# Reordering the mid-iteration work of a five-engine attention and FFN pipeline: the bank schedule, the split Q/K drain, and the placement of normalization

A Trainium2 kernel in raw Bass, reviewed for correctness before it was run.

## The reference

~~~python
import numpy as np
import jax
import jax.numpy as jnp
def _softmax(x, axis=-1):
    return jax.nn.softmax(x, axis=axis)
def _gelu(x):
    return jax.nn.gelu(x, approximate=True)
def _silu(x):
    return jax.nn.silu(x)
def _sigmoid(x):
    return jax.nn.sigmoid(x)
def _layernorm(x, axis=-1, eps=1e-05):
    m = jnp.mean(x, axis=axis, keepdims=True)
    v = jnp.var(x, axis=axis, keepdims=True)
    return (x - m) / jnp.sqrt(v + eps)
def _scatter_add(tgt, idx, src, axis=0):
    return tgt.at[idx].add(src)
def _segment_sum(src, seg, n):
    return jax.ops.segment_sum(src, seg, n)
kernel_name = 'mk_flamingo_gated_d1_seqx_r8_a9c8e6'
def setup_inputs(seed: int=0):
    np.random.seed(seed)
    _w = jnp.asarray
    def _rec_inputs():
        import jax
        import jax.numpy as jnp
        _rk = jax.random.key(seed)
        x = -0.0003929 + 0.9999 * jax.random.normal(jax.random.fold_in(_rk, 1), (16, 128, 256), jnp.float32)
        _lenS = 128 - jax.random.randint(jax.random.fold_in(_rk, 7), (16,), 0, max(1, 128 // 4) + 1, jnp.int32)
        _lenS2 = 128 - jax.random.randint(jax.random.fold_in(_rk, 8), (16,), 0, max(1, 128 // 4) + 1, jnp.int32)
        _ctx_2048P = jax.random.normal(jax.random.fold_in(_rk, 11), (16, 16, 256), jnp.float32)
        _ctx_2048c = jax.random.dirichlet(jax.random.fold_in(_rk, 511), 0.3 * jnp.ones((16,), jnp.float32), (16, 128))
        _ctx_2048t = jnp.einsum('bsk,bkd->bsd', _ctx_2048c, _ctx_2048P)
        _ctx_2048t = _ctx_2048t * jax.lax.rsqrt(jnp.mean(jnp.square(_ctx_2048t)) + 1e-12) * 0.953939
        ctx_2048 = -0.000514642 + 1.00011 * (_ctx_2048t + 0.3 * jax.random.normal(jax.random.fold_in(_rk, 611), (16, 128, 256), jnp.float32))
        _g = jax.random.normal(jax.random.fold_in(_rk, 9001), (2, 1), jnp.float32)
        _g = jnp.sign(_g) * jnp.maximum(jnp.abs(_g), 1.0) + (_g == 0) * 1.0
        g_xattn = _g[0]
        g_ffn = _g[1]
        return (x, ctx_2048, g_xattn, g_ffn)
    x, ctx_2048, g_xattn, g_ffn = _rec_inputs()
    def _L0_xattn_setup():
        import jax, jax.numpy as jnp
        import numpy as np
        DIM = 256
        NHEADS = 32
        HEAD_DIM = DIM // NHEADS
        EPS = 1e-06
        def _rmsnorm(t):
            return t * jax.lax.rsqrt(jnp.mean(t * t, axis=-1, keepdims=True) + EPS)
        key = jax.random.key(seed)
        kx, kc, kq, kk, kv = jax.random.split(key, 5)
        x = jax.random.normal(kx, (2, 512, DIM), dtype=jnp.float32)
        context = jax.random.normal(kc, (2, 64, DIM), dtype=jnp.float32)
        std = 0.02
        Wq = jax.random.normal(kq, (DIM, DIM), dtype=jnp.float32) * std
        Wk = jax.random.normal(kk, (DIM, DIM), dtype=jnp.float32) * std
        Wv = jax.random.normal(kv, (DIM, DIM), dtype=jnp.float32) * std
        return {'x': x, 'context': context, 'Wq': Wq, 'Wk': Wk, 'Wv': Wv}
    _L0_xattn_all = _L0_xattn_setup()
    _L0_xattn_in = {k: v for k, v in _L0_xattn_all.items() if k in ('Wq', 'Wk', 'Wv')}
    del _L0_xattn_all
    def _L0_ffn_setup():
        import jax, jax.numpy as jnp
        import numpy as np
        DIM = 256
        HID = 704
        ZERO_POINT = 128.0
        def _qlinear(x, wq, scale):
            W = (wq.astype(jnp.float32) - ZERO_POINT) * scale[:, None]
            return jnp.einsum('bsd,hd->bsh', x, W)
        key = jax.random.key(seed)
        ks = jax.random.split(key, 7)
        B, S = (4, 256)
        sg = jax.random.uniform(ks[1], (HID,)) * (0.02 / np.sqrt(DIM)) + 0.0001
        su = jax.random.uniform(ks[3], (HID,)) * (0.02 / np.sqrt(DIM)) + 0.0001
        sd = jax.random.uniform(ks[5], (DIM,)) * (0.02 / np.sqrt(HID)) + 0.0001
        return {'x': jax.random.normal(ks[0], (B, S, DIM), dtype=jnp.float32), 'wq_gate': jax.random.randint(ks[2], (HID, DIM), 0, 32, dtype=jnp.int32), 's_gate': sg, 'wq_up': jax.random.randint(ks[4], (HID, DIM), 0, 32, dtype=jnp.int32), 's_up': su, 'wq_down': jax.random.randint(ks[6], (DIM, HID), 0, 32, dtype=jnp.int32), 's_down': sd}
    _L0_ffn_all = _L0_ffn_setup()
    _L0_ffn_in = {k: v for k, v in _L0_ffn_all.items() if k in ('wq_gate', 's_gate', 'wq_up', 's_up', 'wq_down', 's_down')}
    del _L0_ffn_all
    return {'x': x, 'ctx_2048': ctx_2048, 'g_xattn': g_xattn, 'g_ffn': g_ffn, 'L0_xattn_Wq': _L0_xattn_in['Wq'], 'L0_xattn_Wk': _L0_xattn_in['Wk'], 'L0_xattn_Wv': _L0_xattn_in['Wv'], 'L0_ffn_wq_gate': _L0_ffn_in['wq_gate'], 'L0_ffn_s_gate': _L0_ffn_in['s_gate'], 'L0_ffn_wq_up': _L0_ffn_in['wq_up'], 'L0_ffn_s_up': _L0_ffn_in['s_up'], 'L0_ffn_wq_down': _L0_ffn_in['wq_down'], 'L0_ffn_s_down': _L0_ffn_in['s_down']}
def reference(x, ctx_2048, g_xattn, g_ffn, L0_xattn_Wq, L0_xattn_Wk, L0_xattn_Wv, L0_ffn_wq_gate, L0_ffn_s_gate, L0_ffn_wq_up, L0_ffn_s_up, L0_ffn_wq_down, L0_ffn_s_down):
    import jax
    import jax.numpy as jnp
    def _L0_xattn_ref(x, context, Wq, Wk, Wv):
        import jax, jax.numpy as jnp
        import numpy as np
        DIM = 256
        NHEADS = 32
        HEAD_DIM = DIM // NHEADS
        EPS = 1e-06
        def _rmsnorm(t):
            return t * jax.lax.rsqrt(jnp.mean(t * t, axis=-1, keepdims=True) + EPS)
        b, n, _ = x.shape
        m = context.shape[1]
        q = x @ Wq.T
        k_raw = context @ Wk.T
        v_raw = context @ Wv.T
        q = q.reshape(b, n, NHEADS, HEAD_DIM).transpose(0, 2, 1, 3)
        kv = jnp.concatenate([k_raw, v_raw], axis=-1)
        kv = kv.reshape(b, m, NHEADS, HEAD_DIM, 2)
        k = kv[..., 0].transpose(0, 2, 1, 3)
        v = kv[..., 1].transpose(0, 2, 1, 3)
        q = _rmsnorm(q)
        k = _rmsnorm(k)
        scale = HEAD_DIM ** (-0.5)
        scores = jnp.einsum('bhnd,bhmd->bhnm', q, k) * scale
        attn = jax.nn.softmax(scores, axis=-1)
        out = jnp.einsum('bhnm,bhmd->bhnd', attn, v)
        return out.transpose(0, 2, 1, 3).reshape(b, n, NHEADS * HEAD_DIM)
    def _L0_ffn_ref(x, wq_gate, s_gate, wq_up, s_up, wq_down, s_down):
        import jax, jax.numpy as jnp
        import numpy as np
        DIM = 256
        HID = 704
        ZERO_POINT = 128.0
        def _qlinear(x, wq, scale):
            W = (wq.astype(jnp.float32) - ZERO_POINT) * scale[:, None]
            return jnp.einsum('bsd,hd->bsh', x, W)
        gate = _qlinear(x, wq_gate, s_gate)
        gate = jax.nn.silu(gate)
        up = _qlinear(x, wq_up, s_up)
        return _qlinear(gate * up, wq_down, s_down)
    x = x + jnp.tanh(g_xattn[0]) * _L0_xattn_ref(_layernorm(x, axis=-1), ctx_2048, L0_xattn_Wq, L0_xattn_Wk, L0_xattn_Wv)
    x = x + jnp.tanh(g_ffn[0]) * _L0_ffn_ref(_layernorm(x, axis=-1), L0_ffn_wq_gate, L0_ffn_s_gate, L0_ffn_wq_up, L0_ffn_s_up, L0_ffn_wq_down, L0_ffn_s_down)
    return x
_drawn_inputs = setup_inputs
def setup_inputs(seed=0):
    import zlib
    import numpy as np
    out = dict(_drawn_inputs(seed))
    spreads = {}
    factors = {'L0_ffn_s_gate': 8.0, 'L0_ffn_s_up': 8.0, 'L0_ffn_s_down': 8.0}
    for name, (base, spread) in spreads.items():
        noise = np.random.default_rng([zlib.crc32(name.encode()), seed]).standard_normal(out[name].shape)
        drawn = base * np.exp(spread * noise) if base else spread * noise
        out[name] = jnp.asarray(drawn.astype(out[name].dtype))
    for name, factor in factors.items():
        out[name] = (out[name] * factor).astype(out[name].dtype)
    return out
~~~

## The kernel before

This version passed the check below.

Parts that the change does not touch are left out, as marked.

~~~python
from contextlib import ExitStack
import concourse.bass as bass
from concourse import mybir
ALU = mybir.AluOpType
ACT = mybir.ActivationFunctionType
AX = mybir.AxisListType
F32 = mybir.dt.float32
F32R = mybir.dt.float32r
F16 = mybir.dt.float16
I32 = mybir.dt.int32
P = 128
HD = 8
LN_EPS = 1e-5
RMS_EPS = 1e-6
ZERO_POINT = 128.0
MID_SCALE = 0.375 ** 0.2
NEWTON_EXCESS = 0.001
START_SCALE = (0.5 * MID_SCALE / (1 - NEWTON_EXCESS)) ** (1 / 3)
START_BITS = 1593900416.0
ROOT_STEPS = 7
UNIT = 64.0
F32R_INTEGERS = 4096.0
BLOCK = 32
SLOTW = HD + 1
HEADS_PER_OCTET = 8
LOOP = True
def build_program(nc, x, ctx, g_xattn, g_ffn, Wq, Wk, Wv, wq_gate, s_gate, wq_up, s_up, wq_down, s_down, out):
    B, S, D = x.shape
    HID = wq_gate.shape[0]
    H = D // HD
    KC = D // P
    NJ = -(-HID // P)
    LAST = HID - (NJ - 1) * P
    PAIRS = B // 2
    OCTETS = H // HEADS_PER_OCTET
    GROUPS = H // 4
    TOK = 2 * S
    assert S == P and D == 2 * P and H == 32 and B % 2 == 0 and NJ == 6
    def rows(j):
        return P if j < NJ - 1 else LAST
    def place(n):
        region, i, quadrant = (n // 12, n % 12 // 4, n % 4) if n < 24 else (2, (n - 24) // 4, n % 4)
        head = 12 * region + 3 * quadrant + i if region < 2 else 24 + 2 * quadrant + i
        return head, region, quadrant, i
    TASKS = ["turn0", "ffn3", "ffn4", "out0", "stackq0", "stackk0", "qk0", "v0", "ffn5", "y0",
             "turn1", "turn2", "y1", "out1", "stackq1", "stackk1", "qk1", "v1", "ffn0", "ffn1", "ffn2"]
    PREP = {"ffn3": 0, "ffn4": 1, "ffn5": 2, "y0": 3, "turn2": 4, "y1": 5, "ffn0": 6, "ffn1": 7, "ffn2": 8}
    NBANK = 3
    def exists(p, task):
        if task in PREP and p == 0:
            return True
        if task in ("ffn3", "ffn4", "ffn5", "y0", "y1"):
            return 0 <= p - 2 < PAIRS
        if task in ("turn2", "ffn0", "ffn1", "ffn2"):
            return 0 <= p - 1 < PAIRS
        b = 2 * p + int(task[-1])
        ahead = {"out": -1, "sta": 1, "v": 1, "v0": 1, "v1": 1, "tur": 2, "qk0": 2, "qk1": 2}[task[:3]]
        return 0 <= b + ahead < B
    FIRST, FIRST_STEADY, LAST_STEADY = -1, 2, PAIRS - 3
    def use(p, task):
        pos = TASKS.index(task)
        q = p if isinstance(p, int) else FIRST_STEADY
        n = sum(exists(i, t) for i in range(FIRST, q + 1) for k, t in enumerate(TASKS)
                if k % NBANK == pos % NBANK and (i < q or k <= pos))
        return pos % NBANK, n if isinstance(p, int) else n + len(TASKS) // NBANK * (p - FIRST_STEADY)
    BATCHES = ((0, 1), (1, 4), (4, B))
    def since(v, least):
        return v >= least if isinstance(v, int) else True
    with ExitStack() as stack:
        def sb(name, shape, dt=F32):
            return stack.enter_context(nc.sbuf_tensor(name, shape, dt))
        def sem(name):
            return stack.enter_context(nc.semaphore(name))
        x_all = sb("x_all", [P, B, D])
        ctx_sb = sb("ctx_sb", [P, 2, D])
        w_raw = sb("w_raw", [P, 3, KC, D])
        w_hi = sb("w_hi", [P, KC, 3 * D], F32R)
        w_lo = sb("w_lo", [P, KC, 3 * D], F32R)
        gu_int = sb("gu_int", [P, 2, NJ, D], I32)
        dn_int = sb("dn_int", [P, KC, HID], I32)
# ... lines 81 to 133 left out
        score_ps = [stack.enter_context(nc.psum_tensor(f"score_ps{i}", [P, HEADS_PER_OCTET, P], F32)) for i in range(2)]
        pv_ps = stack.enter_context(nc.psum_tensor("pv_ps", [P, 512], F32))
        bank = [stack.enter_context(nc.psum_tensor(f"bank{i}", [P, 512], F32)) for i in range(NBANK)]
# ... lines 137 to 159 left out
        prep_lo = sem("prep_lo")
        filled = [sem(f"filled{i}") for i in range(NBANK)]
        drained = [sem(f"drained{i}") for i in range(NBANK)]
        ctx_turned = sem("ctx_turned")
# ... lines 164 to 231 left out
        def _(sp):
# ... lines 233 to 253 left out
            def iteration(p):
                for e in range(2):
# ... lines 256 to 259 left out
                    if has_tile(p, b + 1):
                        n = 1 - e
                        k, m = use(p, f"stackk{e}")
                        sp.wait_ge(drained[k], m)
                        if not since(b, 1):
# ... lines 265 to 288 left out
        def _(pool):
# ... lines 290 to 321 left out
            def add_attention(p, e):
                b = 2 * p + e - 1
                if has_tile(p, b):
                    k, n = use(p, f"out{e}")
                    pool.wait_ge(drained[k], n)
                    nc.gpsimd.tensor_tensor(tile_of(b), tile_of(b), attn[:], ALU.add).then_inc(x1_ready, 1)
            def add_y(p, e):
                done = 2 * (p - 2) + e
                k, n = use(p, f"y{e}")
                pool.wait_ge(drained[k], n)
                nc.gpsimd.tensor_tensor(y_sb[:, e, :], y_sb[:, e, :], down_scale[:], ALU.mult).then_inc(y_scaled, 1)
                pool.wait_ge(y_scaled, done + 1)
                nc.gpsimd.tensor_tensor(tile_of(done), tile_of(done), y_sb[:, e, :], ALU.add).then_inc(result_ready, 1)
            def qk_norm(p, e):
                b = 2 * p + e
                if not has_tile(p, b + 2):
                    return
                pool.wait_ge(root_steps, (ROOT_STEPS + 1) * (b + 3))
                k, m = use(p, f"qk{e}")
                pool.wait_ge(drained[k], m)
                if since(b, -1):
                    pool.wait_ge(qk_lo_ready, b + 2)
                nc.gpsimd.tensor_tensor(qk_unit[:], qk_raw[:], root_y[:, 0:2 * H].unsqueeze(2).to_broadcast([P, 2 * H, HD]),
                                        ALU.mult).then_inc(unit_ready, 1)
            def real(p, task):
                return here(p, task) and not (isinstance(p, int) and p == 0)
            def split_chunks(p, q, chunks):
                if real(p, f"ffn{chunks[0]}"):
                    for j in chunks:
                        split_hidden(p, q, j)
            def iteration(p):
                split_chunks(p, 2, (3, 4))
                add_attention(p, 0)
                split_chunks(p, 2, (5,))
                qk_norm(p, 0)
                split_qk(p, 0)
                if real(p, "y0"):
                    add_y(p, 0)
                    add_y(p, 1)
                add_attention(p, 1)
                split_chunks(p, 1, (0,))
                qk_norm(p, 1)
                split_chunks(p, 1, (1,))
                split_qk(p, 1)
                split_chunks(p, 1, (2,))
            run(pool, iteration)
        @block.scalar
        def _(act):
            for m in range(3):
                act.wait_ge(w_turned, m + 1)
                nc.scalar.copy(w_hi[:, :, m * D:(m + 1) * D],
                               score_ps[m % 2][:, 0:4, :].rearrange("p (k a) n -> p k (a n)", k=KC)
                               ).then_inc(w_hi_ready, 1)
            act.wait_ge(small_loaded, 16 * 7)
            nc.scalar.activation(tanh_gates[:], gates[:], ACT.Tanh).then_inc(tanh_ready, 1)
            def convert_weights():
                act.wait_ge(minus_ready, 1)
                act.wait_ge(ffn_w_loaded, 16 * 5)
                for k in range(2):
                    nc.scalar.activation(gu_raw[:, k, 0:NJ - 1, :], gu_int[:, k, 0:NJ - 1, :], ACT.Identity,
                                         bias=minus_zero_point[:])
                    nc.scalar.activation(gu_raw[0:LAST, k, NJ - 1, :], gu_int[0:LAST, k, NJ - 1, :], ACT.Identity,
                                         bias=minus_zero_point[0:LAST, :])
                nc.scalar.activation(dn_raw[:], dn_int[:], ACT.Identity, bias=minus_zero_point[:]).then_inc(w_converted, 1)
            def exp_octet(p, e, t):
                b = 2 * p + e
                o = OCTETS * b + t
                if not has_tile(p, b):
                    return
                act.wait_ge(scores_ready, o + 1)
                if since(o, 2):
                    act.wait_ge(pv_done, o - 1)
                nc.scalar.activation(probs[:, t % 2, :], score_ps[t % 2][:].rearrange("p h n -> p (h n)"),
                                     ACT.Exp, scale=float(HD) ** 0.5 / UNIT ** 2).then_inc(probs_ready, 1)
            def drain_pv(p, e):
                b = 2 * p + e
                if has_tile(p, b - 1):
                    act.wait_ge(pv_done, OCTETS * b)
                    nc.scalar.copy(o_turned[:, 1 - e, :], pv_ps[:, 0:3 * P]).then_inc(o_turned_ready, 1)
            def drain_v(p, e):
                b = 2 * p + e
                if not has_tile(p, b + 1):
                    return
                n = 1 - e
                k, m = use(p, f"v{e}")
                act.wait_ge(filled[k], m)
                if not since(b, 0):
                    act.wait_ge(v_ready_ones, 1)
                src = bank[k][:, 0:24 * HD].rearrange("p (t i d) -> p t i d", i=3, d=HD)
                nc.scalar.copy(head_view(n, 0), src)
                src = bank[k][:, 24 * HD:D].rearrange("p (t i d) -> p t i d", i=2, d=HD)
                nc.scalar.copy(head_view(n, 1), src).then_inc(drained[k], 1)
            def turn_hi(p, e):
                b = 2 * p + e
                if has_tile(p, b + 2):
                    k, m = use(p, f"turn{e}")
                    act.wait_ge(filled[k], m)
                    nc.scalar.copy(xc_hi[:, e, :, :].rearrange("p a n -> p (a n)"), bank[k][:]).then_inc(xc_hi_ready, 1)
            def stack_keys(p, e):
                b = 2 * p + e
                if has_tile(p, b + 1):
                    k, m = use(p, f"stackk{e}")
                    act.wait_ge(filled[k], m)
                    nc.scalar.copy(k_stack[:, 1 - e, :, :].rearrange("p g n -> p (g n)"),
                                   bank[k][:].bitcast(F16)).then_inc(drained[k], 1)
            def square(p, e):
                b = 2 * p + e
                if has_tile(p, b + 2):
                    k, m = use(p, f"qk{e}")
                    act.wait_ge(filled[k], m)
                    if since(b, -1):
                        act.wait_ge(sums_ready, b + 2)
                    nc.scalar.activation(squares[:], bank[k][:], ACT.Square).then_inc(squares_ready, 1)
                    if since(b, -1):
                        act.wait_ge(unit_ready, b + 2)
                    nc.scalar.copy(qk_raw[:].rearrange("p h d -> p (h d)"), bank[k][:]).then_inc(drained[k], 1)
            def normalize(p, e):
                b = 2 * p + e + 3
                if not has_tile(p, b):
                    return
                if isinstance(b, int):
                    batch = 1 + [b < last for first, last in BATCHES].index(True)
                    act.wait_ge(x_bias_ready, batch)
                    one = slice(b, b + 1)
                else:
                    one = bass.ds(b, 1)
                if since(b, 2):
                    k, m = use(p, "turn0") if e else use(p - 1, "turn1")
                    act.wait_ge(filled[k], m)
                nc.scalar.activation(xn[:, 1 - e, :], tile_of(b), ACT.Identity, bias=x_bias[:, one],
                                     scale=x_root[1][:, one]).then_inc(xn_ready, 1)
            def normalize2(p, e):
                b = 2 * p + e - 1
                if not has_tile(p, b):
                    return
                act.wait_ge(x1_bias_ready, b + 1)
                if since(b, 2):
                    k, m = use(p if e else p - 1, "turn2")
                    act.wait_ge(filled[k], m)
                nc.scalar.activation(x1n[:, 1 - e, :], tile_of(b), ACT.Identity, bias=x1_bias[:], scale=root_y[:, 2 * H:]).then_inc(x1n_ready, 1)
            def drain_y(p, e):
                task = f"y{e}"
                if not here(p, task):
                    return
                k, m = use(p, task)
                if isinstance(p, int) and p == 0:
                    prep(task, k, m)
                    return
                done = 2 * (p - 2) + e
                act.wait_ge(filled[k], m)
                act.wait_ge(result_ready, done + 1)
                nc.scalar.copy(y_sb[:, e, :], bank[k][:, 0:D]).then_inc(drained[k], 1)
            def tanh_chunk(p, q, j):
                task = f"ffn{j}"
                if not here(p, task):
                    return
                k, m = use(p, task)
                if isinstance(p, int) and p == 0:
                    prep(task, k, m)
                    return
                n = NJ * (p - q) + j
                act.wait_ge(filled[k], m)
                if since(n, 2):
                    act.wait_ge(silu2_ready, n - 1)
                r = rows(j)
                nc.scalar.activation(tanh_g[0:r, j % 2, :], bank[k][0:r, 0:TOK], ACT.Tanh,
                                     scale=half_gate[0:r, j:j + 1]).then_inc(tanh_g_ready, 1)
            def prep(task, k, m):
                part = PREP[task]
                act.wait_ge(filled[k], m)
                if part < NJ:
                    nc.scalar.copy(gu_hi[:, part, :, :, 0:rows(part)],
                                   bank[k][:].rearrange("p (a c n) -> p a c n", a=2, c=KC)[:, :, :, 0:rows(part)]
                                   ).then_inc(prep_hi, 1)
                    return
                for a in range(2):
                    j = 2 * (part - NJ) + a
                    last = nc.scalar.copy(dn_hi[0:rows(j), j, :], bank[k][0:rows(j), a * D:(a + 1) * D])
                last.then_inc(prep_hi, 1)
            def turn2_hi(p):
                if not here(p, "turn2"):
                    return
                k, m = use(p, "turn2")
                if isinstance(p, int) and p == 0:
                    prep("turn2", k, m)
                    return
                act.wait_ge(filled[k], m)
                nc.scalar.copy(x2_hi[:].rearrange("p c n -> p (c n)"), bank[k][:]).then_inc(x2_hi_ready, 1)
            def iteration(p):
                first = isinstance(p, int) and p == 0
                if first:
                    act.wait_ge(scale_steps, 2)
                exp_octet(p, 0, 0)
                drain_pv(p, 0)
                turn_hi(p, 0)
                tanh_chunk(p, 2, 3)
                tanh_chunk(p, 2, 4)
                exp_octet(p, 0, 1)
                stack_keys(p, 0)
                square(p, 0)
                exp_octet(p, 0, 2)
                drain_v(p, 0)
                tanh_chunk(p, 2, 5)
                exp_octet(p, 0, 3)
                normalize2(p, 0)
                normalize(p, 0)
                drain_y(p, 0)
                exp_octet(p, 1, 0)
                drain_pv(p, 1)
                turn_hi(p, 1)
                turn2_hi(p)
                drain_y(p, 1)
                exp_octet(p, 1, 1)
                stack_keys(p, 1)
                square(p, 1)
                exp_octet(p, 1, 2)
                drain_v(p, 1)
                tanh_chunk(p, 1, 0)
                exp_octet(p, 1, 3)
                normalize2(p, 1)
                normalize(p, 1)
                if isinstance(p, int) and p == -1:
                    convert_weights()
                tanh_chunk(p, 1, 1)
                tanh_chunk(p, 1, 2)
            normalize(-2, 1)
            run(act, iteration)
        @block.vector
        def _(dve):
            nc.vector.memset(root_in[:], 1.0)
            nc.vector.memset(weight_max[:], 0.0)
            nc.vector.memset(minus_zero_point[:], -ZERO_POINT).then_inc(minus_ready, 1)
            nc.vector.memset(k_masked[:].bitcast(F32), 0.0).then_inc(km_zeroed, 1)
            def root_chain(buffers, cols, count, before, first=1, last=ROOT_STEPS):
                r_in, y, xy, v, q = (b[:, cols] for b in buffers)
                stt = nc.vector.scalar_tensor_tensor
                steps = (
                    lambda: stt(out=xy, in0=r_in, scalar=-1.0, in1=y, op0=ALU.mult, op1=ALU.mult),
                    lambda: stt(out=v, in0=xy, scalar=1.0, in1=y, op0=ALU.mult, op1=ALU.mult),
                    lambda: stt(out=y, in0=v, scalar=3 * START_SCALE ** 2, in1=y, op0=ALU.add, op1=ALU.mult),
                    lambda: stt(out=xy, in0=r_in, scalar=1.0, in1=y, op0=ALU.mult, op1=ALU.mult),
                    lambda: stt(out=v, in0=xy, scalar=1.0, in1=y, op0=ALU.mult, op1=ALU.mult),
                    lambda: stt(out=q, in0=v, scalar=-10 / 3 * MID_SCALE ** 2, in1=v, op0=ALU.add, op1=ALU.mult),
                    lambda: stt(out=y, in0=q, scalar=5 * MID_SCALE ** 4, in1=y, op0=ALU.add, op1=ALU.mult),
                )
                for n in range(first, last + 1):
                    dve.wait_ge(count, before + n)
                    steps[n - 1]().then_inc(count, 1)
            def x_statistics(i):
                first, last = BATCHES[i]
                dve.wait_ge(x_loaded[i], 16)
                for b in range(first, last):
                    nc.vector.bn_stats(x_stats[:, b, :], x_all[:, b, :]).then_inc(x_stats_ready, 1)
                dve.wait_ge(x_stats_ready, last)
                for b in range(first, last):
                    nc.vector.bn_aggr(x_mean_var[:, b, :], x_stats[:, b, :]).then_inc(x_mean_ready, 1)
                dve.wait_ge(x_mean_ready, last)
                nc.vector.tensor_scalar(x_root[0][:, first:last], x_mean_var[:, first:last, 1], LN_EPS, None,
# ... lines 580 to 627 left out
            def turn_lo(p, e):
                b = 2 * p + e
                if has_tile(p, b + 2):
                    k, m = use(p, f"turn{e}")
                    dve.wait_ge(filled[k], m)
                    dve.wait_ge(xc_hi_ready, b + 3)
                    nc.vector.tensor_tensor(xc_lo[:, e, :, :].rearrange("p a n -> p (a n)"), bank[k][:],
                                            xc_hi[:, e, :, :].rearrange("p a n -> p (a n)").bitcast(F32),
                                            ALU.subtract).then_inc(drained[k], 1)
            def sum_squares(p, e):
                b = 2 * p + e
                if has_tile(p, b + 2):
                    dve.wait_ge(squares_ready, b + 3)
                    nc.vector.tensor_reduce(sums[:], squares[:].rearrange("p (h d) -> p h d", d=HD), AX.X,
                                            ALU.add).then_inc(sums_ready, 1)
            def qk_upper(p, e):
                b = 2 * p + e
                if not has_tile(p, b + 2):
                    return
                dve.wait_ge(unit_ready, b + 3)
                if since(b, -1):
                    k, m = use(p, f"stackk{e}")
                    dve.wait_ge(filled[k], m)
                nc.vector.tensor_copy(qk_parts[:, :, 0, :], qk_unit[:]).then_inc(qk_hi_ready, 1)
            def qk_double(p, e):
# ... lines 653 to 657 left out
                W = HD // 2
# ... lines 659 to 661 left out
            def stack_queries(p, e):
                b = 2 * p + e
                if has_tile(p, b + 1):
                    k, m = use(p, f"stackq{e}")
                    dve.wait_ge(filled[k], m)
                    nc.vector.tensor_copy(q_stack[:, 1 - e, :, :].rearrange("p g n -> p (g n)"),
                                          bank[k][:].bitcast(F16)).then_inc(drained[k], 1)
            def out_reciprocal(p, e):
                b = 2 * p + e - 1
                if has_tile(p, b):
                    k, m = use(p, f"out{e}")
                    dve.wait_ge(filled[k], m)
                    nc.vector.reciprocal(inv_den[:], out_slots(k)[:, :, :, HD]).then_inc(inv_den_ready, 1)
            def out_slots(k):
# ... lines 676 to 683 left out
            def out_divide(p, e):
                b = 2 * p + e - 1
                if not has_tile(p, b):
                    return
                k, m = use(p, f"out{e}")
                dve.wait_ge(gated_inv_ready, b + 1)
                if since(b, 1):
# ... lines 691 to 702 left out
            def gate(p, q, j):
                task = f"ffn{j}"
                if not here(p, task):
                    return
                k, m = use(p, task)
                if isinstance(p, int) and p == 0:
                    prep(task, k, m)
# ... lines 710 to 717 left out
            def up(p, q, j):
                task = f"ffn{j}"
                if not here(p, task) or isinstance(p, int) and p == 0:
                    return
                k, m = use(p, task)
                n = NJ * (p - q) + j
                r = rows(j)
# ... lines 725 to 729 left out
            def upper(p, q, j):
                task = f"ffn{j}"
                if not here(p, task) or isinstance(p, int) and p == 0:
                    return
                k, m = use(p, task)
                r = rows(j)
                dve.wait_ge(drained[k], m)
                nc.vector.tensor_copy(h_hi[0:r, j, :], hidden[0:r, j % 2, :]).then_inc(h_hi_ready, 1)
            def prep(task, k, m):
                part = PREP[task]
                dve.wait_ge(filled[k], m)
                dve.wait_ge(prep_hi, part + 1)
                if part < NJ:
# ... lines 743 to 752 left out
            def turn2_lo(p):
                if not here(p, "turn2"):
                    return
                k, m = use(p, "turn2")
                if isinstance(p, int) and p == 0:
                    prep("turn2", k, m)
                    return
                dve.wait_ge(filled[k], m)
                dve.wait_ge(x2_hi_ready, p)
                nc.vector.tensor_tensor(x2_lo[:].rearrange("p c n -> p (c n)"), bank[k][:],
                                        x2_hi[:].rearrange("p c n -> p (c n)").bitcast(F32),
                                        ALU.subtract).then_inc(drained[k], 1)
            def prep_y(p, e):
                if isinstance(p, int) and p == 0:
                    prep(f"y{e}", *use(p, f"y{e}"))
            def scale_setup():
                dve.wait_ge(small_loaded, 16 * 7)
# ... lines 770 to 789 left out
            def iteration(p):
# ... lines 791 to 803 left out
                statistics2(p, 0)
                sum_squares(p, 0)
                root_inputs(p, 0)
                roots(p, 0, 1, 4)
                gate(p, 2, 5)
                roots(p, 0, 5, 5)
                up(p, 2, 5)
                roots(p, 0, 6, 6)
                upper(p, 2, 5)
                roots(p, 0, 7, 7)
                x1_offset(p, 0)
                prep_y(p, 0)
                qk_upper(p, 0)
                if first:
                    widest_weight()
                qk_double(p, 1)
                turn_lo(p, 1)
                turn2_lo(p)
                prep_y(p, 1)
                out_reciprocal(p, 1)
                gate_reciprocal(p, 1)
                out_divide(p, 1)
                stack_queries(p, 1)
                statistics2(p, 1)
                sum_squares(p, 1)
                root_inputs(p, 1)
                roots(p, 1, 1, 5)
                gate(p, 1, 0)
                roots(p, 1, 6, 6)
                up(p, 1, 0)
                roots(p, 1, 7, 7)
                upper(p, 1, 0)
                roots(p, 1, 8, 7)
                x1_offset(p, 1)
                gate(p, 1, 1)
                qk_upper(p, 1)
                up(p, 1, 1)
                gate(p, 1, 2)
                upper(p, 1, 1)
                up(p, 1, 2)
                upper(p, 1, 2)
                if isinstance(p, int) and p == -1:
                    x_statistics(2)
                    scale_setup()
                if first:
                    any_wide_weight()
            run(dve, iteration)
        @block.tensor
        def _(pe):
            pe.wait_ge(ident_ready, 1)
            for m in range(3):
                pe.wait_ge(w_loaded[min(m, 1)], 16 * (1, 2, 2)[m])
                if m == 2:
                    pe.wait_ge(w_lo_ready, 1)
                for k in range(KC):
                    for c in range(KC):
                        last = nc.tensor.transpose(score_ps[m % 2][:, KC * k + c, :], w_raw[:, m, c, k * P:(k + 1) * P], ident[:])
                last.then_inc(w_turned, 1)
            def claim(p, task):
                k, m = use(p, task)
                if since(m, 2):
                    pe.wait_ge(drained[k], m - 1)
                return k
            def scores(p, e, t):
                b = 2 * p + e
                if not has_tile(p, b):
                    return
                o = OCTETS * b + t
                if t == 0:
                    k, m = use(p, "stackq0") if e else use(p - 1, "stackq1")
                    pe.wait_ge(drained[k], m)
                    pe.wait_ge(km_loaded[e], 64 * (p + 1))
# ... lines 876 to 904 left out
            def v_ready_of(p, b, e):
                if e == 0:
                    k, m = use(p - 1, "v1")
                    return drained[k], m
                k, m = use(p, "v0")
                return drained[k], m
            def turn(p, e):
# ... lines 912 to 920 left out
                for c in range(KC):
                    last = nc.tensor.transpose(bank[k][:, c * P:(c + 1) * P], xn[:, e, c * P:(c + 1) * P], ident[:])
                last.then_inc(filled[k], 1)
            def project(dst, tile, source, column):
                n = 0
# ... lines 926 to 931 left out
            def queries_keys(p, e):
                b = 2 * p + e
                if not has_tile(p, b + 2):
                    return
                k = claim(p, f"qk{e}")
                j, m = use(p, f"turn{e}")
                pe.wait_ge(drained[j], m)
                if isinstance(b, int) and b == -2:
                    pe.wait_ge(w_lo_ready, 3)
                project(bank[k][:, 0:D], e, 0, 0)
                project(bank[k][:, D:2 * D], e, 1, 1).then_inc(filled[k], 1)
            def values(p, e):
                b = 2 * p + e
                if not has_tile(p, b + 1):
                    return
                k = claim(p, f"v{e}")
                project(bank[k][:, 0:D], 1 - e, 1, 2).then_inc(filled[k], 1)
            def stacks(p, e):
                b = 2 * p + e
# ... lines 951 to 954 left out
                for name in ("stackq", "stackk"):
# ... lines 956 to 959 left out
                    for g in range(GROUPS):
                        h = 4 * g + (0 if name == "stackq" else H)
                        src = qk_parts[:, h:h + 4, :, :].rearrange("p h a d -> p (h a d)")
                        last = nc.tensor.transpose(dst[:, g * P:(g + 1) * P], src, ident16[:])
                    last.then_inc(filled[k], 1)
            def out_rows(p, e):
                b = 2 * p + e
# ... lines 967 to 970 left out
                for r in range(3):
                    last = nc.tensor.transpose(bank[k][:, r * P:(r + 1) * P], o_turned[:, 1 - e, r * P:(r + 1) * P], ident[:])
                last.then_inc(filled[k], 1)
            def prep(task):
                part = PREP[task]
# ... lines 976 to 983 left out
                else:
                    for a in range(2):
                        j = 2 * (part - NJ) + a
                        for c in range(KC):
                            col = a * D + c * P
                            last = nc.tensor.transpose(bank[k][0:rows(j), col:col + P], dn_raw[:, c, j * P:j * P + rows(j)], ident[:])
                last.then_inc(filled[k], 1)
            def turn2(p):
                if not here(p, "turn2"):
                    return
                if isinstance(p, int) and p == 0:
                    return prep("turn2")
                k = claim(p, "turn2")
                pe.wait_ge(x1n_ready, 2 * p)
                for c in range(KC):
                    for e in range(2):
                        last = nc.tensor.transpose(bank[k][:, c * TOK + e * P:c * TOK + (e + 1) * P], x1n[:, e, c * P:(c + 1) * P], ident[:])
                last.then_inc(filled[k], 1)
            def chunk(p, j, wide_weights):
                task = f"ffn{j}"
                if not here(p, task):
# ... lines 1005 to 1008 left out
                if j == 0:
                    i, m = use(p, "turn2")
                    pe.wait_ge(drained[i], m)
                r = rows(j)
                for a in range(2):
                    n = 0
                    for c in range(KC):
                        for w, xx in products(wide_weights, gu_hi, gu_lo, x2_hi, x2_lo):
                            n += 1
                            last = nc.tensor.matmul(bank[k][0:r, a * TOK:(a + 1) * TOK], w[:, j, a, c, 0:r], xx[:, c, :],
                                                    start=(n == 1), stop=(n == (4 if wide_weights else 2) * KC))
                last.then_inc(filled[k], 1)
            def products(wide_weights, w_upper, w_lower, upper, lower):
                pairs = [(w_upper, upper), (w_upper, lower)]
                return pairs + [(w_lower, upper), (w_lower, lower)] if wide_weights else pairs
            def down(p, e, wide_weights):
                task = f"y{e}"
                if not here(p, task):
                    return
                if isinstance(p, int) and p == 0:
                    return prep(task)
                k = claim(p, task)
                n = 0
                for j in range(NJ):
                    if e == 0 and j >= 3:
                        pe.wait_ge(h_lo_ready, NJ * (p - 2) + j + 1)
                    r = rows(j)
                    for w, hh in products(wide_weights, dn_hi, dn_lo, h_hi, h_lo):
                        n += 1
                        last = nc.tensor.matmul(bank[k][:, 0:D], hh[0:r, j, e * P:(e + 1) * P], w[0:r, j, :],
                                                start=(n == 1), stop=(n == (4 if wide_weights else 2) * NJ))
                last.then_inc(filled[k], 1)
            def iteration(p, wide_weights=False):
                scores(p, 0, 0)
                weigh(p, 0, 0)
                turn(p, 0)
                chunk(p, 3, wide_weights)
                chunk(p, 4, wide_weights)
                scores(p, 0, 1)
                out_rows(p, 0)
                weigh(p, 0, 1)
                stacks(p, 0)
                queries_keys(p, 0)
                scores(p, 0, 2)
                weigh(p, 0, 2)
                values(p, 0)
                chunk(p, 5, wide_weights)
                scores(p, 0, 3)
                weigh(p, 0, 3)
                down(p, 0, wide_weights)
                scores(p, 1, 0)
                weigh(p, 1, 0)
                turn(p, 1)
                turn2(p)
                down(p, 1, wide_weights)
                scores(p, 1, 1)
                out_rows(p, 1)
                weigh(p, 1, 1)
                stacks(p, 1)
                queries_keys(p, 1)
                scores(p, 1, 2)
                weigh(p, 1, 2)
                values(p, 1)
                chunk(p, 0, wide_weights)
                scores(p, 1, 3)
                weigh(p, 1, 3)
                chunk(p, 1, wide_weights)
                chunk(p, 2, wide_weights)
            for p in range(FIRST, 1):
                iteration(p)
            pe.wait_ge(w_max_steps, 4)
            any_wide = pe.alloc_register("any_wide")
            pe.reg_load(any_wide, wide[:])
            with pe.If_ne(any_wide, 0):
                run(pe, lambda p: iteration(p, True), 1)
            with pe.Else():
                run(pe, lambda p: iteration(p, False), 1)
INPUTS = ["x", "ctx_2048", "g_xattn", "g_ffn", "L0_xattn_Wq", "L0_xattn_Wk", "L0_xattn_Wv", "L0_ffn_wq_gate",
          "L0_ffn_s_gate", "L0_ffn_wq_up", "L0_ffn_s_up", "L0_ffn_wq_down", "L0_ffn_s_down"]
def kernel(**inputs):
    import numpy as np
    import concourse.bacc as bacc
    from concourse.bass_utils import run_bass_kernel_spmd
    nc = bacc.Bacc("TRN2", target_bir_lowering=False, num_devices=1)
    arrays, args = {}, []
    for name in INPUTS:
        a = np.ascontiguousarray(inputs[name])
        arrays[f"{name}_dram"] = a
        args.append(nc.dram_tensor(f"{name}_dram", a.shape, mybir.dt.from_np(a.dtype), kind="ExternalInput").ap())
    x = arrays["x_dram"]
    args.append(nc.dram_tensor("out_dram", x.shape, mybir.dt.from_np(x.dtype), kind="ExternalOutput").ap())
    build_program(nc, *args)
    result = run_bass_kernel_spmd(nc, [arrays], core_ids=[0])
    return result.results[0]["out_dram"]
~~~

## The change

The change shortens the critical path inside each half-iteration of the software pipeline. FFN chunks 5 and 0 are issued before the value projections, so their tanh work reaches ScalarE earlier. The Q/K drain is split, so the squares that feed the root chain go out first and the raw copy follows later. The next tile's normalization moves forward, and the Q/K hi/lo split on VectorE and GpSimd is placed ahead of the FFN work for chunks 1 and 2. Bank numbers and semaphore targets follow automatically from the edited `TASKS` list.

~~~diff
--- before.py
+++ after.py
@@ -41,10 +41,10 @@
     def place(n):
         region, i, quadrant = (n // 12, n % 12 // 4, n % 4) if n < 24 else (2, (n - 24) // 4, n % 4)
         head = 12 * region + 3 * quadrant + i if region < 2 else 24 + 2 * quadrant + i
         return head, region, quadrant, i
-    TASKS = ["turn0", "ffn3", "ffn4", "out0", "stackq0", "stackk0", "qk0", "v0", "ffn5", "y0",
-             "turn1", "turn2", "y1", "out1", "stackq1", "stackk1", "qk1", "v1", "ffn0", "ffn1", "ffn2"]
+    TASKS = ["turn0", "ffn3", "ffn4", "out0", "stackq0", "stackk0", "qk0", "ffn5", "v0", "y0",
+             "turn1", "turn2", "y1", "out1", "stackq1", "stackk1", "qk1", "ffn0", "v1", "ffn1", "ffn2"]
     PREP = {"ffn3": 0, "ffn4": 1, "ffn5": 2, "y0": 3, "turn2": 4, "y1": 5, "ffn0": 6, "ffn1": 7, "ffn2": 8}
     NBANK = 3
     def exists(p, task):
         if task in PREP and p == 0:
@@ -360,11 +360,10 @@
                     add_y(p, 1)
                 add_attention(p, 1)
                 split_chunks(p, 1, (0,))
                 qk_norm(p, 1)
-                split_chunks(p, 1, (1,))
                 split_qk(p, 1)
-                split_chunks(p, 1, (2,))
+                split_chunks(p, 1, (1, 2))
             run(pool, iteration)
         @block.scalar
         def _(act):
             for m in range(3):
@@ -431,8 +430,13 @@
                     act.wait_ge(filled[k], m)
                     if since(b, -1):
                         act.wait_ge(sums_ready, b + 2)
                     nc.scalar.activation(squares[:], bank[k][:], ACT.Square).then_inc(squares_ready, 1)
+            def copy_qk(p, e):
+                b = 2 * p + e
+                if has_tile(p, b + 2):
+                    k, m = use(p, f"qk{e}")
+                    act.wait_ge(filled[k], m)
                     if since(b, -1):
                         act.wait_ge(unit_ready, b + 2)
                     nc.scalar.copy(qk_raw[:].rearrange("p h d -> p (h d)"), bank[k][:]).then_inc(drained[k], 1)
             def normalize(p, e):
@@ -516,33 +520,35 @@
                 turn_hi(p, 0)
                 tanh_chunk(p, 2, 3)
                 tanh_chunk(p, 2, 4)
                 exp_octet(p, 0, 1)
+                normalize(p, 0)
                 stack_keys(p, 0)
                 square(p, 0)
                 exp_octet(p, 0, 2)
+                tanh_chunk(p, 2, 5)
+                copy_qk(p, 0)
                 drain_v(p, 0)
-                tanh_chunk(p, 2, 5)
                 exp_octet(p, 0, 3)
                 normalize2(p, 0)
-                normalize(p, 0)
                 drain_y(p, 0)
                 exp_octet(p, 1, 0)
                 drain_pv(p, 1)
                 turn_hi(p, 1)
                 turn2_hi(p)
                 drain_y(p, 1)
                 exp_octet(p, 1, 1)
+                normalize(p, 1)
                 stack_keys(p, 1)
                 square(p, 1)
                 exp_octet(p, 1, 2)
+                tanh_chunk(p, 1, 0)
+                copy_qk(p, 1)
                 drain_v(p, 1)
-                tanh_chunk(p, 1, 0)
                 exp_octet(p, 1, 3)
-                normalize2(p, 1)
-                normalize(p, 1)
                 if isinstance(p, int) and p == -1:
                     convert_weights()
+                normalize2(p, 1)
                 tanh_chunk(p, 1, 1)
                 tanh_chunk(p, 1, 2)
             normalize(-2, 1)
             run(act, iteration)
@@ -834,10 +840,10 @@
                 roots(p, 1, 7, 7)
                 upper(p, 1, 0)
                 roots(p, 1, 8, 7)
                 x1_offset(p, 1)
+                qk_upper(p, 1)
                 gate(p, 1, 1)
-                qk_upper(p, 1)
                 up(p, 1, 1)
                 gate(p, 1, 2)
                 upper(p, 1, 1)
                 up(p, 1, 2)
@@ -1049,11 +1055,11 @@
                 weigh(p, 0, 1)
                 stacks(p, 0)
                 queries_keys(p, 0)
                 scores(p, 0, 2)
+                chunk(p, 5, wide_weights)
                 weigh(p, 0, 2)
                 values(p, 0)
-                chunk(p, 5, wide_weights)
                 scores(p, 0, 3)
                 weigh(p, 0, 3)
                 down(p, 0, wide_weights)
                 scores(p, 1, 0)
@@ -1066,11 +1072,11 @@
                 weigh(p, 1, 1)
                 stacks(p, 1)
                 queries_keys(p, 1)
                 scores(p, 1, 2)
+                chunk(p, 0, wide_weights)
                 weigh(p, 1, 2)
                 values(p, 1)
-                chunk(p, 0, wide_weights)
                 scores(p, 1, 3)
                 weigh(p, 1, 3)
                 chunk(p, 1, wide_weights)
                 chunk(p, 2, wide_weights)
~~~

## The check

The check is the build for the chip, then a run in the instruction-level simulator with its race detector on. The run must end, and the outputs must be finite and agree with the reference within bounds. The ways it can end:

A. it passes
B. a data race: two accesses to the same memory (SBUF, PSUM or DRAM) that nothing orders, a PSUM bank conflict among them
C. a semaphore race: a wait that different increments can meet, or an increment or clear that is not ordered with a wait and can change what the wait sees
D. deadlock or hang: instructions wait on each other for ever, whether the build finds the cycle, the simulator stops, or the run times out
E. NaN or inf turns up in an output or on the way
F. wrong values: finite, but they differ from the reference by more than the check allows
G. a read of memory that was never written or still holds another tile's data, or an access out of bounds
H. the build refuses the kernel: no space, an operand or instruction that the hardware rules do not allow, or a check of the builder such as low-precision accumulation
I. the chip stops the program with an error

## The review, before the run

**PSUM bank rotation (highest risk).** `use` derives bank and count from the position in `TASKS`, so PE issue order must match the list within each bank. After the change the banks are:
- Bank 0: turn0, out0, qk0, y0, y1, stackk1, v1.
- Bank 1: ffn3, stackq0, ffn5, turn1, out1, qk1, ffn1.
- Bank 2: ffn4, stackk0, v0, turn2, stackq1, ffn0, ffn2.

PE `iteration` issues chunk 5 before `values(p, 0)` and chunk 0 before `values(p, 1)`, which agrees. `claim` still waits `drained[k], m - 1`. Fills and drains on one bank therefore alternate strictly, and each `drained` value has one possible increment.

**Symbolic counts.** `use(p - 1, ...)` in the loop subtracts 7, so at p = 2 exactly seven tasks must separate the two uses. Iteration 1 lacks ffn3, ffn4, ffn5, y0 and y1.
- turn1 (position 10): out1, qk1, ffn1, then four in iteration 2, total 7.
- turn2 (11): stackq1, ffn0, ffn2, then four, total 7.
- stackq1 (14): ffn0, ffn2, then five, total 7.
- v1 (now 18, last in bank 0): none, then seven, total 7.

A symbolic `use(p - 1, "stackq0")` would now be wrong, because ffn5 follows it in bank 1. No shown code makes that call.

**Prologue counts at p = -1.** Bank 0 holds turn0, qk0, stackk1, v1. `values(-1, 1)` waits for 3 drains, the third from `stack_keys(-1, 1)`, which ACT runs before `drain_v`. At p = 0, `weigh` and turn0's claim need the fourth, from `drain_v(-1, 1)`. Sound.

**Split of `square` and `copy_qk`.**
- `squares` keeps its `sums_ready` wait and `qk_raw` keeps its `unit_ready` wait.
- The bank is released only by the later copy, on the same in-order engine. The old code relied on the same order.
- ACT now blocks on ffn5 before copying qk0. PE's chunk 5 needs stackq0 drained by DVE, not qk0, so there is no cycle. y0, which does need qk0 drained, comes later on PE.
- In the second half, ffn0 needs stackq1 drained, and ffn1 needs qk1. Both are upstream.

**`normalize` moved up.** It writes `xn[:, 1 - e, :]` after waiting for the last reader, turn1 of p-1 or turn0 of p. Both are already filled at the new place. `xn_ready` increments keep their order. `normalize(-1, 0)` now waits for `x_bias_ready` 2 before `square(-1, 0)`. That would hang if `x_statistics(1)` ran on DVE after `sum_squares`. The visible `iteration` calls only batch 2, and the 13 hidden lines before `statistics2` are just enough for the mirrored first-half calls. `normalize(0, 1)` needs batch 3, which DVE finishes at the end of its iteration -1.

**DVE and Pool order.** `qk_upper(p, 1)` needs `qk_norm(p, 1)`. That needs chunk 0 split, the roots done and qk1 copied, all before it. `split_qk(p, 1)` needs `qk_hi_ready` from that `qk_upper`. Chunks 1 and 2 follow in both queues. `x1_offset(p, 1)` still precedes `qk_upper`, so `normalize2` is not held up. `h_lo_ready` increments stay in chunk order.

**Buffers relying on program order.**
- `x2_hi`/`x2_lo`: chunk 5 still precedes turn2 on PE.
- `h_hi`: ffn0 still follows y1.
- `xc_hi` slots: v0 still precedes turn1, and v1 precedes the next turn0.
- `root_y` and `x1_bias`: `normalize2(p, e)` still precedes the next `square`.
- `qk_parts`: `qk_upper` still waits for `filled` of stackk.

**Prep pass at p = 0.** ACT and DVE both meet parts 0 to 8 in order, so `prep_hi` targets match.

**PSUM sharing.** The Trainium skill's page "PSUM — Partial Sum Buffer" makes any two engines on one bank and quadrant a collision. ACT alone reads the qk and v banks. ffn and turn banks pass from ACT to DVE under semaphores.

**Numerics and shapes.** No arithmetic, dtype or slice changes; ffn5 still uses 64 rows.

Least trusted: the earlier wait for `x_bias_ready` in iteration -1, because its producer's call is not visible.

A 89%, B 3%, C 1%, D 4%, E 0.5%, F 1%, G 0.5%, H 0.5%, I 0.5%

Forecast: A.

## The result

The version failed with a data race.

~~~text
RaceCondition: Single-core race (core 0)
READ(h_lo) without proper synchronization with prior op WRITE(h_lo) which is Pool instruction #144, but this READ is only synchronized with Pool instructions through #143.
Prior Instruction I-492 :  PL TensorTensor wait:S[h_hi_ready]>=45 out=[dt.float32r@h_lo_set+512:[[1536, 128], [1, 256]]] in=[dt.float32@hidden_set:[[512, 128], [1, 256]], dt.float32@h_hi_set+512:[[1536, 128], [1, 256]]] op=AluOpType.subtract  update:S[h_lo_ready]++1
Current Instruction I-5887 :  PE Matmult out=[dt.float32@bank0_set:[[512, 128], [1, 256]]] in=[dt.float32r@dn_hi_set+512:[[1536, 128], [1, 256]], dt.float32r@h_lo_set+512:[[1536, 128], [1, 128]]] start_tensor_calc=False stop_tensor_calc=False tile_size=(128, 128) tile_position=(0, 0) 
~~~

## The repair

A later version passed the same check. Against the failing version:

~~~diff
--- before.py
+++ after.py
@@ -1030,19 +1030,19 @@
             def down(p, e, wide_weights):
                 task = f"y{e}"
                 if not here(p, task):
                     return
                 if isinstance(p, int) and p == 0:
                     return prep(task)
                 k = claim(p, task)
                 n = 0
                 for j in range(NJ):
-                    if e == 0 and j >= 3:
+                    if e == 0:
                         pe.wait_ge(h_lo_ready, NJ * (p - 2) + j + 1)
                     r = rows(j)
                     for w, hh in products(wide_weights, dn_hi, dn_lo, h_hi, h_lo):
                         n += 1
                         last = nc.tensor.matmul(bank[k][:, 0:D], hh[0:r, j, e * P:(e + 1) * P], w[0:r, j, :],
                                                 start=(n == 1), stop=(n == (4 if wide_weights else 2) * NJ))
                 last.then_inc(filled[k], 1)
             def iteration(p, wide_weights=False):
                 scores(p, 0, 0)
~~~

## Why

**Which access.** In `down`, PE waits for the low halves of the hidden tile only under `if e == 0 and j >= 3:`. For j = 0, 1 and 2 nothing waits on `h_lo_ready`. Those reads relied on other waits that happened to imply the Pool writes were done.

The message gives the trip.
- The Pool write waits for `h_hi_ready` >= 45. It writes `h_lo_set+512`, which is j = 2 at 256 elements per chunk. 45 = 6*7 + 2 + 1, so this is chunk 2 of pair 7, the last pair. Pool does it in iteration 8 (`split_chunks(p, 1, ...)`).
- The PE read has the same offset 512, a width of 128, and `dn_hi_set+512`. Offset 512 without +128 means e = 0, so it is `down(9, 0)`, j = 2.

**What ordered it before.** In iteration 9 only ffn3, ffn4, ffn5, y0 and y1 exist, so PE's waits before y0's matmuls are few.

In the old `TASKS`, ffn5 stood at position 8, bank 2. Its predecessor on that bank in iteration 9 is ffn4, at position 2. `claim` for chunk 5 therefore waited until ffn4 was drained.

`upper` waits on `drained[k]` before it reads `hidden[0:r, j % 2, :]`, so the drain of an ffn bank comes from `up`, which writes `hidden`. `hidden` has two slots, so `up` for chunk n must wait until Pool has finished n - 2. That wait should sit in the omitted body of `up`. For ffn4 of pair 7, n = 46, so it needs `h_lo_ready` >= 45: exactly chunk 2's write. PE inherited that order.

**What the change did.** Swapping ffn5 and v0 puts ffn5 at position 7, bank 1. Its predecessor there is ffn3 (position 1), n = 45, which implies only `h_lo_ready` >= 44, chunk 1. y0's claim adds nothing later: its predecessor on bank 0 is y1 of iteration 8.

At iteration 8 `qk_norm(p, 1)` has no tile, and `split_qk` should have none either. Pool then runs chunks 1 and 2 back to back. That fits "only synchronized with Pool instructions through #143" against a write that is #144.

**Why only at the end.** Up to iteration 7, `stackk0` exists and shares bank 2 with ffn4, so its claim still makes PE wait for ffn4's drain. In iteration 8 there are no stacks, but y0's claim waits for out0's drain by DVE. The DVE lines that would place ffn4's `up` before that drain are left out. The run reports no race there.

**The repair.** The single change, `if e == 0:`, makes PE wait for `NJ * (p - 2) + j + 1` at every j: 45 for the racing read. Pool's splits raise `h_lo_ready`, as the message shows, in chunk order, so the wait names the producer itself. This cures the fault rather than quieting the checker, and the version passed. The waits for j = 0 and 1 make explicit what the ffn3 drain already implied. `down(9, 1)` is covered because it follows on the same engine.

The other edits (the split `square`/`copy_qk`, the earlier `normalize`, the merged Pool chunks, the moved `qk_upper`) play no part in iteration 9's missing order and stay in the repaired version.

**Not settled.** The body of `up`, the `claim` calls in `chunk` and `stacks`, and the part of `split_hidden` that fixes one instruction per chunk are inferred, not printed. The message also does not say whether the read fetched old bytes in this run.

## On a chip

It could: the engines run independently, and the Trainium skill's page "Trainium Architecture — The Big Picture" calls unsynchronized access to the same memory a real hazard. If Pool were late, PE would multiply an earlier pair's low half of chunk 2 and give slightly wrong rows for the last pair, with no error. Nothing shown says whether the timing would ever go that way; ffn3's processing and chunk 5's matmuls stand between the two.

## The review in hindsight

The review listed the new banks, ffn5 in bank 1 included, and checked that fills and drains alternate. It did not ask which other orders had hung on ffn5 waiting for ffn4's drain.

For the hidden tile it wrote "`h_lo_ready` increments stay in chunk order" and "`h_hi`: ffn0 still follows y1". The first concerns increments, the second a write after a read. Neither asks what makes `down` wait for the low halves of chunks 0 to 2. The printed guard `if e == 0 and j >= 3:` shows that `down` has no direct wait for them.

It walked the prologue at p = -1 but not the last iterations; in iteration 9 `exists` leaves only ffn3, ffn4, ffn5, y0 and y1. With those five tasks the predecessor of ffn5 is ffn3. The two slots in `hidden[0:r, j % 2, :]` then give chunk 1 and not chunk 2. The body of `up` was not printed, but this arithmetic did not need it.

The place it trusted least, `x_bias_ready` in iteration -1, was not the fault. A data race got 3%.

## What to carry to other kernels

When buffers rotate by position in a list, moving a task can change which earlier task it waits for, and with it any order that other reads inherited through that wait. For each read without a wait on its producer's semaphore, name the chain that orders it and recount the chain under the new rotation. Do this in the last trips of a pipeline too, where most tasks and their waits are absent. A direct wait on the producer's own count, as in the repair, does not depend on the bank rotation, but it still needs that count's increments to keep their order.
